# A change to a kernel

A Trainium2 kernel in Tile. Each change is traced through the code before it is run; then its result is given, and at the end why.

## The inputs

The reference program's inputs, by name, type and shape:

~~~text
L0_attn_a_hidden_states: float32 [2, 512, 512]
L0_attn_a_q_codes: int32 [512, 4096]
L0_attn_a_q_scales: float32 [4, 4096]
L0_attn_a_k_codes: int32 [512, 1024]
L0_attn_a_k_scales: float32 [4, 1024]
L0_attn_a_v_codes: int32 [512, 1024]
L0_attn_a_v_scales: float32 [4, 1024]
L0_attn_a_o_codes: int32 [4096, 512]
L0_attn_a_o_scales: float32 [32, 512]
L0_attn_b_Wq: float32 [512, 512]
L0_attn_b_Wk: float32 [512, 128]
L0_attn_b_Wv: float32 [512, 128]
L0_attn_b_Wo: float32 [512, 512]
L0_ffn_gate_w: float32 [8, 512]
L0_ffn_lora_A: float32 [8, 64, 512]
L0_ffn_lora_B: float32 [8, 512, 64]
~~~

## The kernel

This version passes the check below.

~~~python
from contextlib import ExitStack
import numpy as np
import concourse.bass as bass
import concourse.tile as tile
from concourse import mybir
from concourse.bass import ts
from concourse.masks import make_causal_mask, make_identity
from concourse._compat import with_exitstack
F32 = mybir.dt.float32
I32 = mybir.dt.int32
F32R = mybir.dt.float32r
AF = mybir.ActivationFunctionType
ALU = mybir.AluOpType
AX = mybir.AxisListType
PSUM = bass.MemoryType.PSUM
P = 128
B, S, DM = 2, 512, 512
NT = S // P
NC = DM // P
A_NH, A_NKV, A_HD = 32, 8, 128
A_G = A_NH // A_NKV
U = 512
B_NH, B_NKV, B_HD = 32, 8, 16
B_G = B_NH // B_NKV
STRIP = 32
NE, RANK = 8, 64
EPS = 1e-5
MASK = -1e30
@with_exitstack
def kernel_body(
    ctx: ExitStack,
    tc: tile.TileContext,
    x_in: bass.AP,
    q_codes: bass.AP,
    q_scales: bass.AP,
    k_codes: bass.AP,
    k_scales: bass.AP,
    v_codes: bass.AP,
    v_scales: bass.AP,
    o_codes: bass.AP,
    o_scales: bass.AP,
    wq_b: bass.AP,
    wkv_b: bass.AP,
    wo_b: bass.AP,
    gate_w: bass.AP,
    lora_a: bass.AP,
    lora_b: bass.AP,
    rope_a: bass.AP,
    rope_b: bass.AP,
    out: bass.AP,
):
    nc = tc.nc
    const = ctx.enter_context(tc.tile_pool(name="const", bufs=1))
    big = ctx.enter_context(tc.tile_pool(name="big", bufs=2))
    small = ctx.enter_context(tc.tile_pool(name="small", bufs=4))
    x = {}
    def load_x(which, b, pool, tag):
        xb = pool.tile([P, NT, DM], F32, tag=tag, name=f"x_{which}_{b}")
        for t in range(NT):
            nc.sync.dma_start(xb[:, t, :], x_in[b, ts(t, P), :])
            x[b, t] = xb[:, t, :]
    ident = const.tile([P, P], F32, tag="ident", name="ident")
    make_identity(nc, ident)
    mask = const.tile([P, P], F32, tag="mask", name="mask")
    make_causal_mask(nc, mask, MASK)
    tri = const.tile([P, S], F32, tag="tri", name="tri")
    nc.gpsimd.memset(tri[:, : S - P], 0.0)
    nc.gpsimd.tensor_copy(tri[:, S - P :], mask)
    eps = const.tile([P, 1], F32, tag="eps", name="eps")
    nc.gpsimd.memset(eps, EPS)
    root = const.tile([P, 1], F32, tag="root", name="root")
    nc.scalar.activation(root, eps, AF.Sqrt)
    order = const.tile([P, NE], F32, tag="order", name="order")
    for e in range(NE):
        nc.gpsimd.memset(order[:, e : e + 1], float(NE - e))
    def norm_transposed(b, which, pool, tag, take=None):
        var = small.tile([P, NT, 2], F32, tag="mv", name=f"mv_{which}_{b}")
        for t in range(NT):
            st = small.tile([P, 6], F32, tag="st", name=f"st_{which}_{b}_{t}")
            nc.vector.bn_stats(st, x[b, t])
            nc.vector.bn_aggr(var[:, t, :], st)
        std = small.tile([P, NT], F32, tag="std", name=f"std_{which}_{b}")
        nc.scalar.activation(std, var[:, :, 1], AF.Sqrt, bias=eps)
        rstd = small.tile([P, NT], F32, tag="rstd", name=f"rstd_{which}_{b}")
        nc.vector.reciprocal(rstd, std)
        xT = None if take else xtp.tile([P, NC, S], F32, tag="xnT", name=f"xnT_{which}_{b}")
        for t in range(NT):
            xn = x[b, t] if take else lnp.tile([P, DM], F32, tag="xn", name=f"xn_{which}_{b}_{t}")
            nc.vector.tensor_scalar(
                xn, x[b, t], var[:, t, 0:1], rstd[:, t : t + 1], ALU.subtract, ALU.mult
            )
            pt = pool.tile([P, NC, P], F32, tag=tag, name=f"pxT_{which}_{b}_{t}")
            for c in range(NC):
                nc.tensor.transpose(pt[:, c, :], xn[:, ts(c, P)], ident)
            if take:
                take(t, pt)
            else:
                nc.scalar.copy(xT[:, :, ts(t, P)], pt)
        return xT
    homes, banks, lora = {}, [], {}
    def place(kind, shape, name):
        if kind == "bank":
            pool, tag = banks[0]
            banks.append(banks.pop(0))
        else:
            pool, tag = homes[kind]
        return pool.tile(shape, F32, tag=tag, name=name)
    gw = const.tile([P, NC, STRIP], F32, tag="gw", name="gw")
    nc.gpsimd.memset(gw, 0.0)
    fold = const.tile([P, NE], F32, tag="fold", name="fold")
    nc.vector.tensor_reduce(
        fold, ident.rearrange("p (c e) -> p e c", e=STRIP)[:, :NE, :], AX.X, ALU.add
    )
    gate = ctx.enter_context(tc.tile_pool(name="gate", bufs=1))
    def load_lora(pool, tags):
        for k, src in (("a", lora_a), ("b", lora_b)):
            if k in tags:
                lora[k] = pool.tile([P, NC, DM], F32, tag=tags[k], name=f"lora_{k}")
                nc.sync.dma_start(lora[k], src.rearrange("(c p) n -> p c n", p=P))
    def halves(src, hi, lo):
        nc.scalar.copy(hi, src)
        nc.vector.tensor_tensor(lo, src, hi.bitcast(F32), ALU.subtract)
    MM = 0.9
    def norm_parts(b, which):
        var = small.tile([P, NT, 2], F32, tag="mv", name=f"mv_{which}_{b}")
        for t in range(NT):
            st = small.tile([P, 6], F32, tag="st", name=f"st_{which}_{b}_{t}")
            nc.vector.bn_stats(st, x[b, t])
            nc.vector.bn_aggr(var[:, t, :], st)
        std = small.tile([P, NT], F32, tag="std", name=f"std_{which}_{b}")
        nc.scalar.activation(std, var[:, :, 1], AF.Sqrt, bias=eps)
        rstd = small.tile([P, NT], F32, tag="rstd", name=f"rstd_{which}_{b}")
        nc.vector.reciprocal(rstd, std)
        yield 7.0
        xT = place("xT", [P, NC, S], f"xnT_{which}_{b}")
        for t in range(NT):
            xn = place("xn", [P, DM], f"xn_{which}_{b}_{t}")
            nc.vector.tensor_scalar(
                xn, x[b, t], var[:, t, 0:1], rstd[:, t : t + 1], ALU.subtract, ALU.mult
            )
            pt = place("bank", [P, NC, P], f"pxT_{which}_{b}_{t}")
            for c in range(NC):
                nc.tensor.transpose(pt[:, c, :], xn[:, ts(c, P)], ident)
            nc.scalar.copy(xT[:, :, ts(t, P)], pt)
            yield MM
        return xT
    def experts(b, which, store):
        xT = yield from norm_parts(b, which)
        nm = f"{which}_{b}"
        def st(tag, n=1):
            return gate.tile([P, NT, n], F32, tag=tag, name=f"{tag}_{nm}")
        def each(a):
            return a.to_broadcast([P, NT, NE])
        pg = place("bank", [P, S], f"pg_{nm}")
        for c in range(NC):
            nc.tensor.matmul(pg[ts(c, STRIP)], gw[:, c, :], xT[:, c, :], start=True, stop=True)
        shares = place("xn", [P, S], f"shares_{nm}")
        nc.scalar.copy(shares, pg)
        yield MM
        hT = place("hT", [P, NC, S], f"hT_{nm}")
        def ranks(er):
            ph = place("bank", [P, S], f"ph_{nm}_{er}")
            for c in range(NC):
                nc.tensor.matmul(
                    ph, lora["a"][:, c, ts(er, P)], xT[:, c, :], start=(c == 0), stop=(c == NC - 1)
                )
                if c == NC - 1:
                    nc.scalar.copy(hT[:, er, :], ph)
                yield MM
        yield from ranks(0)
        lg = place("bank", [P, NT, NE], f"lg_{nm}")
        for t in range(NT):
            nc.tensor.matmul(lg[:, t, :], shares[:, ts(t, P)], fold, start=True, stop=True)
        mx, pr, den, rden = st("gmx"), st("gp", NE), st("gden"), st("grden")
        nc.vector.tensor_reduce(mx, lg, AX.X, ALU.max)
        nc.vector.tensor_tensor(pr, lg, each(mx), ALU.subtract)
        nc.scalar.activation(pr, pr, AF.Exp)
        nc.vector.tensor_reduce(den, pr, AX.X, ALU.add)
        nc.vector.reciprocal(rden, den)
        nc.vector.tensor_tensor(pr, pr, each(rden), ALU.mult)
        yield MM
        best, hot = [], []
        left = pr
        for n in range(2):
            m, key, km, oh = st(f"m{n}"), st(f"key{n}", NE), st(f"km{n}"), st(f"oh{n}", NE)
            nc.vector.tensor_reduce(m, left, AX.X, ALU.max)
            nc.vector.tensor_tensor(key, left, each(m), ALU.is_equal)
            nc.vector.tensor_tensor(
                key, key, order.unsqueeze(1).to_broadcast([P, NT, NE]), ALU.mult
            )
            nc.vector.tensor_reduce(km, key, AX.X, ALU.max)
            nc.vector.tensor_tensor(oh, key, each(km), ALU.is_equal)
            best.append(m)
            hot.append(oh)
            if n == 0:
                left = st("left", NE)
                nc.vector.scalar_tensor_tensor(left, oh, -2.0, pr, ALU.mult, ALU.add)
        tot, rtot, w = st("tot"), st("rtot"), st("gw", NE)
        nc.vector.tensor_tensor(tot, best[0], best[1], ALU.add)
        nc.vector.reciprocal(rtot, tot)
        nc.vector.tensor_tensor(w, hot[0], hot[1], ALU.add)
        nc.vector.tensor_tensor(w, w, pr, ALU.mult)
        nc.vector.tensor_tensor(w, w, each(rtot), ALU.mult)
        for er in range(1, NC):
            yield from ranks(er)
        for t in range(NT):
            we = place("we", [P, NE, RANK], f"we_{nm}_{t}")
            nc.gpsimd.tensor_copy(we, w[:, t, :].unsqueeze(2).to_broadcast([P, NE, RANK]))
            wef = we.rearrange("p e r -> p (e r)")
            tp = place("bank", [P, NC, P], f"wT_{nm}_{t}")
            for er in range(NC):
                nc.tensor.transpose(tp[:, er, :], wef[:, ts(er, P)], ident)
            part = hT[:, :, ts(t, P)]
            nc.vector.tensor_tensor(part, part, tp, ALU.mult)
            yield MM
        for t in range(NT):
            py = place("bank", [P, DM], f"py_{nm}_{t}")
            for c in range(NC):
                nc.tensor.matmul(
                    py, hT[:, c, ts(t, P)], lora["b"][:, c, :], start=(c == 0), stop=(c == NC - 1)
                )
                if c == NC - 1:
                    nc.vector.tensor_tensor(x[b, t], x[b, t], py, ALU.add)
                    if store:
                        nc.sync.dma_start(out[b, ts(t, P), :], x[b, t])
                yield MM
    with ExitStack() as actx:
        xp = actx.enter_context(tc.tile_pool(name="xa", bufs=1))
        kvp = actx.enter_context(tc.tile_pool(name="kv", bufs=4))
        tabs = actx.enter_context(tc.tile_pool(name="tabs", bufs=1))
        rp = actx.enter_context(tc.tile_pool(name="rope", bufs=2))
        qtp = actx.enter_context(tc.tile_pool(name="qT", bufs=4))
        pp = actx.enter_context(tc.tile_pool(name="p", bufs=2))
        ptp = actx.enter_context(tc.tile_pool(name="pT", bufs=2))
        atp = actx.enter_context(tc.tile_pool(name="attnT", bufs=2))
        accp = actx.enter_context(tc.tile_pool(name="acc", bufs=1))
        wkvp = actx.enter_context(tc.tile_pool(name="wkv", bufs=2))
        wpool = actx.enter_context(tc.tile_pool(name="w", bufs=4))
        ps_tp = actx.enter_context(tc.tile_pool(name="ps_tp", bufs=2, space=PSUM))
        ps_o = actx.enter_context(tc.tile_pool(name="ps_o", bufs=2, space=PSUM))
        ps_mm = actx.enter_context(tc.tile_pool(name="ps_mm", bufs=2, space=PSUM))
        ps_sc = actx.enter_context(tc.tile_pool(name="ps_sc", bufs=2, space=PSUM))
        def own_scales(scales, rows, what):
            sc = rp.tile([P, P], F32, tag="own", name=f"rows_{what}")
            nc.sync.dma_start(sc[:rows], scales.rearrange("u (r d) -> (u r) d", d=P))
            tp = ps_o.tile([P, P], F32, tag="o", name=f"ps_s_{what}")
            nc.tensor.transpose(tp[:, :rows], sc[:rows], ident[:rows, :rows])
            own = tabs.tile([P, P], F32, tag=f"s{what}", name=f"s_{what}")
            nc.vector.tensor_copy(own[:, :rows], tp[:, :rows])
            return own
        def whole(codes, u, what, pool=wpool, gpsimd=False):
            cd = big.tile([P, NC * U], I32, tag="big", name=f"codes_{what}_{u}")
            nc.sync.dma_start(cd, codes[u])
            w = pool.tile([P, NC, U], F32R, tag="w", name=f"w_{what}_{u}")
            wf = w.rearrange("p c n -> p (c n)")
            if gpsimd:
                nc.gpsimd.tensor_scalar(wf, cd, -8.0, 1.0, ALU.add, ALU.mult)
            else:
                nc.scalar.activation(wf, cd, AF.Copy, bias=-8.0)
            return w
        wkv, xh, xl, own = {}, {}, {}, {}
        load_x("a", 0, ptp, "pT")
        own["k"] = own_scales(k_scales, 2 * 4 * NC, "k")
        wkv["k"] = whole(k_codes, 0, "k", wkvp, gpsimd=True)
        own["q"] = own_scales(q_scales, 8 * 4 * NC, "q")
        wq = {0: whole(q_codes, 0, "q")}
        load_x("a", 1, ptp, "pT")
        def two_parts(b):
            xh[b] = xp.tile([P, NC, S], F32R, tag=f"xh{b}", name=f"xh_{b}")
            xl[b] = xp.tile([P, NC, S], F32R, tag=f"xl{b}", name=f"xl_{b}")
            norm_transposed(
                b, "a", ps_tp, "tp",
                lambda t, pt: halves(pt, xh[b][:, :, ts(t, P)], xl[b][:, :, ts(t, P)]),
            )
        two_parts(0)
        tab = tabs.tile([P, 2, S], F32, tag="tab", name="tab")
        nc.sync.dma_start(tab, rope_a)
        own["v"] = own_scales(v_scales, 2 * 4 * NC, "v")
        wkv["v"] = whole(v_codes, 0, "v", wkvp, gpsimd=True)
        two_parts(1)
        so = own_scales(o_scales, A_NH * NC, "o")
        acc = {b: accp.tile([P, NC, S], F32, tag=f"acc{b}", name=f"acc_{b}") for b in range(B)}
        def projected(kind, w, u, h, b, nm):
            r = rp.tile([P, S], F32, tag=f"r{kind}", name=f"r_{nm}")
            for c in range(NC):
                ps = ps_mm.tile([P, S], F32, tag="mm", name=f"ps_{nm}_{c}")
                nc.tensor.matmul(ps, w[:, c, ts(h, A_HD)], xh[b][:, c, :], start=True, stop=False)
                nc.tensor.matmul(ps, w[:, c, ts(h, A_HD)], xl[b][:, c, :], start=False, stop=True)
                n = (u * NC + c) * 4 + h
                s = own[kind][:, n : n + 1]
                if c == 0:
                    nc.scalar.activation(r, ps, AF.Copy, scale=s)
                else:
                    nc.vector.scalar_tensor_tensor(r, ps, s, r, ALU.mult, ALU.add)
                yield
            return r
        def rotated(dst, kind, w, u, h, b, nm):
            r = yield from projected(kind, w, u, h, b, nm)
            rs = rp.tile([P, S], F32, tag=f"rs{kind}", name=f"rs_{nm}")
            nc.vector.tensor_tensor(rs[0:64], r[64:128], tab[64:128, 1, :], ALU.mult)
            nc.vector.tensor_tensor(rs[64:128], r[0:64], tab[0:64, 1, :], ALU.mult)
            nc.gpsimd.tensor_tensor(r, r, tab[:, 0, :], ALU.mult)
            nc.gpsimd.tensor_tensor(dst, r, rs, ALU.add)
            yield
        def values_of(dst, w, u, h, b, nm):
            r = yield from projected("v", w, u, h, b, nm)
            tp = ps_tp.tile([P, NT, P], F32, tag="tp", name=f"tp_{nm}")
            for t in range(NT):
                nc.tensor.transpose(tp[:, t, :], r[:, ts(t, P)], ident)
            nc.scalar.copy(dst, tp)
            yield
        def softmaxed(prs, qT, kT, nm):
            for i in range(NT):
                n = (i + 1) * P
                if i % 2 == 0:
                    den = small.tile([P, 2], F32, tag="den", name=f"den_{nm}_{i}")
                sc = ps_sc.tile([P, S], F32, tag="sc", name=f"sc_{nm}_{i}")
                nc.tensor.matmul(sc[:, :n], qT[:, ts(i, P)], kT[:, :n], start=True, stop=True)
                nmx = small.tile([P, 1], F32, tag="nmx", name=f"nmx_{nm}_{i}")
                nc.vector.tensor_tensor_reduce(
                    sc[:, :n], sc[:, :n], tri[:, S - n :], -(A_HD**-0.5), 3e38,
                    ALU.add, ALU.min, nmx,
                )
                pr = pp.tile([P, n], F32, tag=f"p{i}", name=f"p_{nm}_{i}")
                nc.scalar.activation(
                    pr, sc[:, :n], AF.Exp, bias=nmx, scale=-1.0,
                    accum_out=den[:, i % 2 : i % 2 + 1],
                )
                prs.append(pr)
                if i % 2:
                    rden = small.tile([P, 2], F32, tag="rden", name=f"rden_{nm}_{i}")
                    nc.vector.reciprocal(rden, den)
                    for j in (i - 1, i):
                        nc.gpsimd.tensor_scalar(
                            prs[j], prs[j], rden[:, j % 2 : j % 2 + 1], 1.0, ALU.mult, ALU.mult
                        )
                yield
        def weighted(ah, al, prs, v, nm):
            pT = ptp.tile([P, NT, S], F32, tag="pT", name=f"pT_{nm}")
            for i in range(NT):
                tp = ps_tp.tile([P, NT, P], F32, tag="tp", name=f"tp_{nm}_{i}")
                for j in range(i + 1):
                    nc.tensor.transpose(tp[:, j, :], prs[i][:, ts(j, P)], ident)
                nc.scalar.copy(pT[:, 0 : i + 1, ts(i, P)], tp[:, 0 : i + 1, :])
                yield
            av = ps_tp.tile([P, S], F32, tag="tp", name=f"av_{nm}")
            for j in range(NT):
                nc.tensor.matmul(
                    av[:, j * P :], v[:, j, :], pT[:, j, j * P :], start=(j == 0), stop=(j == NT - 1)
                )
            halves(av, ah, al)
            yield
        def output(w, h, head, b, ah, al, nm):
            for n in range(NC):
                ps = ps_o.tile([P, S], F32, tag="o", name=f"ps_o_{nm}_{n}")
                nc.tensor.matmul(ps, w[:, h, ts(n, P)], ah, start=True, stop=False)
                nc.tensor.matmul(ps, w[:, h, ts(n, P)], al, start=False, stop=True)
                s, to = so[:, head * NC + n : head * NC + n + 1], acc[b][:, n, :]
                if head == 0:
                    nc.scalar.activation(to, ps, AF.Copy, scale=s)
                elif n == 0:
                    part = rp.tile([P, S], F32, tag="part", name=f"part_{nm}")
                    nc.scalar.activation(part, ps, AF.Copy, scale=s)
                    nc.gpsimd.tensor_tensor(to, to, part, ALU.add)
                else:
                    nc.vector.scalar_tensor_tensor(to, ps, s, to, ALU.mult, ALU.add)
                yield
        def in_turn(*stages):
            stages = list(stages)
            while stages:
                stages = [st for st in stages if next(st, stages) is not stages]
        def added(b):
            for t in range(NT):
                tp = place("bank", [P, NC, P], f"px_{b}_{t}")
                for n in range(NC):
                    nc.tensor.transpose(tp[:, n, :], acc[b][:, n, ts(t, P)], ident)
                nc.vector.tensor_tensor(
                    x[b, t], x[b, t], tp.rearrange("p n f -> p (n f)"), ALU.add
                )
                yield
        def paired(stage):
            for _ in range(4):
                next(stage, None)
                next(stage, None)
                yield
        kTs, vs = {}, {}
        def keys_values(g):
            u, h = divmod(g, 4)
            if g == 4:
                wkv["k"] = whole(k_codes, u, "k", wkvp)
                wkv["v"] = whole(v_codes, u, "v", wkvp)
            for b in range(B):
                kTs[g, b] = kvp.tile([P, S], F32, tag="kT", name=f"kT_{g}_{b}")
                vs[g, b] = kvp.tile([P, NT, P], F32, tag="v", name=f"v_{g}_{b}")
                yield from rotated(kTs[g, b], "k", wkv["k"], u, h, b, f"k_{g}_{b}")
                yield from values_of(vs[g, b], wkv["v"], u, h, b, f"v_{g}_{b}")
        def chain(*stages):
            for stage in stages:
                yield from stage
        def some(stage, n):
            for _ in range(n):
                next(stage, None)
                yield
        more = keys_values(0)
        in_turn(some(more, 5))
        units = [(g, b, h) for g in range(A_NKV) for b in range(B) for h in range(A_G)]
        wo, qTs, prs, ats = {}, {}, {}, {}
        for n in range(len(units) + 4):
            turn = []
            def at(lag):
                if 0 <= n - lag < len(units):
                    g, b, h = units[n - lag]
                    return (g, b, h, f"{g}_{b}_{h}")
            if at(3):
                g, b, h, nm = at(3)
                ats[g, b, h] = [
                    atp.tile([P, S], F32R, tag=f"a{k}", name=f"a{k}_{nm}") for k in "hl"
                ]
                turn.append(weighted(*ats[g, b, h], prs.pop((g, b, h)), vs[g, b], nm))
            if at(0):
                g, b, h, nm = at(0)
                if (b, h) == (0, 0):
                    if g:
                        wq[g] = whole(q_codes, g, "q")
                    wo[g] = whole(o_codes, g, "o")
                    after = keys_values(g + 1) if g + 1 < A_NKV else iter(())
                    more = chain(more, after)
                qTs[g, b, h] = qtp.tile([P, S], F32, tag="qT", name=f"qT_{nm}")
                turn.append(rotated(qTs[g, b, h], "q", wq[g], g, h, b, f"q_{nm}"))
            if at(4):
                g, b, h, nm = at(4)
                turn.append(output(wo[g], h, g * A_G + h, b, *ats.pop((g, b, h)), nm))
            if at(2):
                g, b, h, nm = at(2)
                prs[g, b, h] = []
                turn.append(softmaxed(prs[g, b, h], qTs.pop((g, b, h)), kTs[g, b], nm))
            turn.append(some(more, 3 + (units[min(n, 63)][0] == 0)))
            if n == 60:
                nc.sync.dma_start(gw[:, :, :NE], gate_w)
                load_lora(wkvp, {"a": "w", "b": "w"})
                for b in range(B):
                    load_x("r", b, big, "big")
                homes.update(xT=(wpool, "w"), hT=(wpool, "w"), xn=(rp, "rq"), we=(rp, "rsq"))
                banks[:] = [(ps_mm, "mm"), (ps_sc, "sc")]
                early = chain(added(0), experts(0, "f1", False))
            if n >= 64:
                turn.append(paired(early))
            in_turn(*turn)
        in_turn(added(1), early)
    xtp = ctx.enter_context(tc.tile_pool(name="xnT", bufs=2))
    w2 = ctx.enter_context(tc.tile_pool(name="w2", bufs=1))
    load_lora(w2, {"a": "la"})
    wq2 = w2.tile([P, NC, DM], F32, tag="wq2", name="wq2")
    nc.sync.dma_start(wq2, wq_b.rearrange("(c p) n -> p c n", p=P))
    wkv2 = w2.tile([P, NC, 256], F32, tag="wkv2", name="wkv2")
    nc.sync.dma_start(wkv2, wkv_b.rearrange("(c p) n -> p c n", p=P))
    tabb = w2.tile([P, NT, 4, B_HD], F32, tag="tabb", name="tabb")
    nc.sync.dma_start(tabb, rope_b)
    load_lora(w2, {"b": "lb"})
    wo2 = w2.tile([P, NC, DM], F32, tag="wo2", name="wo2")
    for sp in range(4):
        for par in range(2):
            at = sp * STRIP + par * B_HD
            for kh in range(2):
                nc.sync.dma_start(
                    wo2[at : at + B_HD, 2 * kh : 2 * kh + 2, :],
                    wo_b.rearrange("(k s g r d) n -> k s r d g n", k=2, s=4, g=2, r=2)[kh, sp, par],
                )
    HALF = P // 2
    NQ = 5
    qs = [w2.tile([P, 2, S], F32, tag=f"qs{n}", name=f"qs_{n}") for n in range(NQ)]
    ks = [w2.tile([P, 4, S], F32, tag=f"ks{n}", name=f"ks_{n}") for n in range(2)]
    HM = HALF + 2
    mmp = [w2.tile([P, NT, HM], F32R, tag=f"mm{n}", name=f"mm_{n}") for n in range(2)]
    vpads = [
        w2.tile([P, NT, 2, 4, STRIP], F32, tag=f"vpad{n}", name=f"vpad_{n}") for n in range(B)
    ]
    for pad in (*ks, *qs, *vpads, *(mm.bitcast(F32) for mm in mmp)):
        nc.gpsimd.memset(pad, 0.0)
    for pad in ks:
        for sp in range(4):
            at = (1 - sp % 2) * HALF
            nc.gpsimd.memset(pad[at : at + 2, sp, :], -1.0)
    for pad in vpads:
        for t in range(NT):
            for kh in range(2):
                nc.gpsimd.memset(pad[:, t, kh, :, B_HD : B_HD + 1], 1.0)
    temps = ctx.enter_context(tc.tile_pool(name="temps", bufs=4))
    wep = ctx.enter_context(tc.tile_pool(name="we", bufs=2))
    bp = ctx.enter_context(tc.tile_pool(name="b", bufs=1))
    hp = ctx.enter_context(tc.tile_pool(name="hT", bufs=1))
    hlp = ctx.enter_context(tc.tile_pool(name="hl", bufs=1))
    dram = ctx.enter_context(tc.tile_pool(name="dram", bufs=2, space=bass.MemoryType.DRAM))
    ptp = ctx.enter_context(tc.tile_pool(name="pT2", bufs=6))
    ps_x = ctx.enter_context(tc.tile_pool(name="ps_x", bufs=5, space=PSUM))
    ps_n = ctx.enter_context(tc.tile_pool(name="ps_n", bufs=1, space=PSUM))
    ps_f = ctx.enter_context(tc.tile_pool(name="ps_f", bufs=2, space=PSUM))
    homes.update(xT=(xtp, "xnT"), xn=(temps, "t"), hT=(hp, "hT"), we=(wep, "we"))
    ALONE, BESIDE = [(ps_x, "x")], [(ps_f, "f")]
    banks[:] = ALONE
    def rope_heads(ps, nh, t, first, nm):
        hd = B_HD // 2
        src = ps.rearrange("p (h d) -> p h d", d=B_HD)
        rc = temps.tile([P, B_NH, B_HD], F32, tag="t", name=f"rc_{nm}")
        rs = temps.tile([P, B_NH, B_HD], F32, tag="t", name=f"rs_{nm}")
        cos, sin = tabb[:, t, first : first + 1, :], tabb[:, t, first + 1 : first + 2, :]
        nc.vector.tensor_tensor(rc[:, :nh], src, cos.to_broadcast([P, nh, B_HD]), ALU.mult)
        for to, of in ((0, hd), (hd, 0)):
            nc.vector.tensor_tensor(
                rs[:, :nh, to : to + hd],
                src[:, :, of : of + hd],
                sin[:, :, to : to + hd].to_broadcast([P, nh, hd]),
                ALU.mult,
            )
        turned = temps.tile([P, B_NH * B_HD], F32, tag="rot", name=f"rot_{nm}", bufs=2)
        nc.gpsimd.tensor_tensor(
            turned[:, : nh * B_HD].rearrange("p (b d h) -> p b h d", d=B_HD, h=B_NKV),
            rc[:, :nh].rearrange("p (b h) d -> p b h d", h=B_NKV),
            rs[:, :nh].rearrange("p (b h) d -> p b h d", h=B_NKV),
            ALU.add,
        )
        return turned
    qTs, khls = {}, {}
    def projections(b):
        xT = yield from norm_parts(b, "b")
        v = vpads[b]
        khl = khls[b] = bp.tile([P, 2, S], F32R, tag="khl", name=f"khl_{b}")
        def keys_turned(t, rk):
            tp = place("bank", [P, P], f"tpk_{b}_{t}")
            nc.tensor.transpose(tp, rk[:, :P], ident)
            halves(tp, khl[:, 0, ts(t, P)], khl[:, 1, ts(t, P)])
        old = None
        for t in range(NT):
            nm = f"b_{b}_{t}"
            pkv = place("bank", [P, DM], f"pkv_{nm}")
            for c in range(NC):
                nc.tensor.matmul(
                    pkv[:, :256], xT[:, c, ts(t, P)], wkv2[:, c, :], start=(c == 0), stop=(c == NC - 1)
                )
                if c == 1:
                    yield MM
            rk = rope_heads(pkv[:, 0:128], B_NKV, t, 0, f"k{nm}")
            for kh in range(2):
                nc.scalar.copy(
                    v[:, t, kh, :, :B_HD],
                    pkv[:, 128 + kh * 64 : 192 + kh * 64].rearrange("p (s d) -> p s d", d=B_HD),
                )
            if old:
                keys_turned(*old)
            old = t, rk
            yield MM
        qT = qTs[b] = bp.tile([P, NC, S], F32, tag=f"qT{b}", name=f"qT_{b}")
        def queries_turned(t, rq):
            tp = place("bank", [P, NC, P], f"tpq_{b}_{t}")
            for c in range(NC):
                nc.tensor.transpose(tp[:, c, :], rq[:, ts(c, P)], ident)
            nc.scalar.copy(qT[:, :, ts(t, P)], tp)
        for t in range(NT):
            nm = f"b_{b}_{t}"
            pq = place("bank", [P, DM], f"pq_{nm}")
            for c in range(NC):
                nc.tensor.matmul(
                    pq, xT[:, c, ts(t, P)], wq2[:, c, :], start=(c == 0), stop=(c == NC - 1)
                )
                if c == 0 and t == 0:
                    keys_turned(*old)
                if c == NC - 1:
                    rq = rope_heads(pq, B_NH, t, 2, f"q{nm}")
                yield MM
            if t:
                queries_turned(*old)
                yield 0.5
            old = t, rq
        yield 3 * MM
        queries_turned(*old)
    pairs = [
        (b, kh, g, pr) for b in range(B) for kh in range(2) for g in range(B_G) for pr in range(2)
    ]
    STEPS, LEAD, HELD = 3, 8, 1
    mms, nums, oNs, pTs = {}, {}, {}, {}
    dens = {}
    def spread(hl, nm, order):
        to = dram.tile([4, P, S], F32, tag=f"spread{nm[0]}", name=f"spread_{nm}")
        for twice in range(2):
            nc.sync.dma_start(
                to[order[twice]].rearrange("n r s -> r n s"), hl.bitcast(F32)
            )
        return to.rearrange("n (d h) s -> (n d) h s", h=B_NKV)
    kparts, qparts = {}, {}
    def keys_in(b, kh):
        if kh == 0:
            kparts[b] = spread(khls[b], f"k_{b}", (slice(0, 4, 2), slice(1, 4, 2)))
        for h in range(2):
            nc.sync.dma_start(
                ks[kh][ts(h, HALF), h : 4 : 2, :], kparts[b][:, kh * 4 + h : kh * 4 + 4 : 2, :]
            )
    def queries_halved(p):
        b, kh, g, _ = pairs[p]
        hl = hlp.tile([P, 2, S], F32R, tag="hl", name=f"hl_{p}")
        src = qTs[b][:, kh * 2 + g // 2, :]
        nc.scalar.copy(hl[:, 0, :], src)
        nc.gpsimd.tensor_tensor(hl[:, 1, :], src, hl[:, 0, :].bitcast(F32), ALU.subtract)
        to = spread(hl, f"q_{p}", (slice(0, 2), slice(2, 4)))
        for n in range(4):
            qparts[p + n] = to
    def queries_in(p):
        _, _, g, pr = pairs[p]
        of = qparts.pop(p)
        for h in range(2):
            nc.sync.dma_start(qs[p % NQ][ts(h, HALF), h, :], of[:, (g % 2) * 4 + pr * 2 + h, :])
    def maxima():
        for p, (b, kh, g, pr) in enumerate(pairs):
            q, k = qs[p % NQ].bitcast(F32R), ks[kh].bitcast(F32R)
            top = small.tile([P, NT, 2], F32, tag="top", name=f"top_{p}")
            for tiles in ((0, 1), (3,), (2,)):
                sc = [
                    ps_x.tile([P, S], F32, tag="x", name=f"sc_b_{p}_{tiles[0]}_{h}")
                    for h in range(2)
                ]
                parts, at = [], 0
                for i in tiles:
                    n = (i + 1) * P
                    parts += [(i, n, h, sc[h][:, at : at + n]) for h in range(2)]
                    at += n
                for i, n, h, part in parts:
                    rows = ts(h, HALF)
                    nc.tensor.matmul(
                        part, q[rows, h, ts(i, P)], k[rows, pr * 2 + h, :n], start=True, stop=True
                    )
                for i, n, h, part in parts:
                    nc.vector.tensor_tensor_reduce(
                        part, part, tri[:, S - n :], 1.0, -3e38, ALU.add, ALU.max,
                        top[:, i, h : h + 1],
                    )
                if tiles == (2,):
                    mm = mms[p] = mmp[p % len(mmp)]
                    for h in range(2):
                        at = (1 - h) * HALF
                        nc.gpsimd.tensor_copy(mm[:, :, at], top[:, :, h])
                        nc.gpsimd.tensor_tensor(
                            mm[:, :, at + 1], top[:, :, h], mm[:, :, at].bitcast(F32), ALU.subtract
                        )
                yield
    def maxima_in(p):
        mm = mms.pop(p).bitcast(F32)
        tp = ps_x.tile([P, S], F32, tag="x", name=f"tpm_{p}")
        for t in range(NT):
            nc.tensor.transpose(tp[:HM, ts(t, P)], mm[:, t, :], ident)
        for h in range(2):
            rows = slice((1 - h) * HALF, (1 - h) * HALF + 2)
            nc.scalar.copy(qs[p % NQ][rows, h, :].bitcast(F32R), tp[rows, :])
    due = []
    def probabilities():
        for p, (b, kh, g, pr) in enumerate(pairs):
            q, k = qs[p % NQ].bitcast(F32R), ks[kh].bitcast(F32R)
            for tiles in ((0,), (1,), (3, 2)):
                wide = sum(S - j * P for j in tiles)
                for h in range(2):
                    sp = pr * 2 + h
                    st = ps_x.tile([P, S], F32, tag="x", name=f"st_b_{p}_{tiles[0]}_{h}")
                    pT = ptp.tile(
                        [P, wide], F32, tag=f"pT{wide}", name=f"pT_b_{p}_{tiles[0]}_{h}",
                        bufs=5 if wide == S else 8,
                    )
                    at = 0
                    for j in tiles:
                        n = S - j * P
                        nc.tensor.matmul(
                            st[:, at : at + n], k[:, sp, ts(j, P)], q[:, h, j * P :],
                            start=True, stop=True,
                        )
                        pTs[b, kh, g, j, sp] = pT[:, at : at + n]
                        at += n
                    nc.scalar.activation(pT, st[:, :wide], AF.Exp)
                    diag = pT[:, : len(tiles) * P].rearrange("p (m n) -> p m n", n=P)
                    nc.gpsimd.affine_select(
                        diag, diag, [[0, len(tiles)], [1, P]], ALU.is_ge, 0.0,
                        base=0, channel_multiplier=-1,
                    )
                if pr == 1:
                    for j in sorted(tiles):
                        pT4 = [pTs.pop((b, kh, g, j, n)) for n in range(4)]
                        due.append(lambda a=(b, kh, g, j, pT4): weighted_b(*a))
                yield
    def weighted_b(b, kh, g, j, pT):
        first, last = j == 0, j == NT - 1
        if first:
            nums[b, kh, g] = ps_n.tile([P, S], F32, tag="num", name=f"num_b_{b}_{kh}_{g}")
        for sp in range(4):
            nc.tensor.matmul(
                nums[b, kh, g][ts(sp, STRIP), j * P :], vpads[b][:, j, kh, sp, :], pT[sp],
                start=first, stop=last,
            )
        if not last:
            return
        c, par = kh * 2 + g // 2, g % 2
        if par == 0:
            got = oNs[b, c] = bp.tile([P, S], F32, tag="oN", name=f"oN_b_{b}_{c}", bufs=6)
        else:
            got = temps.tile([P, S], F32, tag="t", name=f"o1_b_{b}_{c}")
        nc.scalar.copy(got, nums.pop((b, kh, g)))
        row, pair = (c % 2) * 2 + par, (b, kh)
        if row == 0:
            dens[pair] = bp.tile([P, S], F32, tag=f"dens{kh}", name=f"dens_b_{b}_{kh}")
            nc.gpsimd.memset(dens[pair], 1.0)
        nc.sync.dma_start(dens[pair][row:P:STRIP, :], got[B_HD:P:STRIP, :])
        if par == 1:
            for sp in range(4):
                at = sp * STRIP
                nc.sync.dma_start(oNs[b, c][at + B_HD : at + STRIP, :], got[at : at + B_HD, :])
        if row == 3:
            quotients.append(divided(b, kh))
    quotients, ready = [], set()
    def divided(b, kh):
        for _ in range(2):
            yield MM
        rden = temps.tile([P, S], F32, tag="t", name=f"rden_b_{b}_{kh}")
        for n in range(2):
            part = ts(n, S // 2)
            nc.vector.reciprocal(rden[:, part], dens[b, kh][:, part])
            yield MM
        for n in range(2):
            c = kh * 2 + n
            rb = temps.tile([P, S], F32, tag="t", name=f"rb_b_{b}_{c}")
            nc.vector.stream_shuffle(rb, rden, [n * 2 + par for par in range(2) for _ in range(B_HD)])
            yield MM
            nc.vector.tensor_tensor(oNs[b, c], oNs[b, c], rb, ALU.mult)
            ready.add((b, c))
    def output_b(b, cs):
        while not all((b, c) in ready for c in cs):
            yield MM
        for i in range(NT):
            po = place("bank", [P, DM], f"po_{b}_{i}_{cs[0]}")
            for c in cs:
                nc.tensor.matmul(
                    po, oNs[b, c][:, ts(i, P)], wo2[:, c, :], start=(c == cs[0]), stop=(c == cs[-1])
                )
                if c == cs[-1]:
                    nc.vector.tensor_tensor(x[b, i], x[b, i], po, ALU.add)
                yield MM
    def run(*stages):
        stages = list(stages)
        while stages:
            stages = [st for st in stages if next(st, stages) is not stages]
    def chain(*stages):
        for st in stages:
            yield from st
    def parts(stage, n):
        for _ in range(n):
            next(stage, None)
    later, now = experts(1, "f1", False), projections(0)
    parts(later, 6)
    while next(now, None) is not None:
        parts(now, 1)
        parts(later, 1)
    for kh in range(2):
        keys_in(0, kh)
    queries_halved(0)
    for p in range(2):
        queries_in(p)
    parts(later, 14)
    ms, ps = maxima(), probabilities()
    total = len(pairs) * STEPS
    half = total // 2
    banks[:] = BESIDE
    side = chain(later, projections(1))
    pace, left, col = 1.05, 0.0, 0.0
    for step in range(total + LEAD):
        with tc.manual_schedule(engines={mybir.EngineType.PE}):
            if step == half - 8:
                run(side)
                keys_in(1, 0)
            if step == half - 4:
                side = output_b(0, (0, 1))
                pace, left = 0.38, 0.0
            if step == half + LEAD:
                keys_in(1, 1)
            if step == half + LEAD + 10:
                side = chain(side, output_b(0, (2, 3)), experts(0, "f2", True))
                pace, left = 1.05, 0.0
            if step == total - 6:
                side = chain(output_b(1, (0, 1)), side)
                pace, left = 1.5, 0.0
            quotients[:] = [q for q in quotients if next(q, None) is not None]
            p, at = divmod(step + 4, STEPS)
            if at == 0 and p % 4 == 3 and p + 1 < len(pairs):
                queries_halved(p + 1)
            if at == 0 and 2 <= p < len(pairs):
                queries_in(p)
            p, at = divmod(step - 4, STEPS)
            if at == 0 and 0 <= p < len(pairs):
                maxima_in(p)
            if LEAD <= step:
                next(ps)
            if step < total:
                next(ms)
            col += 2 / 3
            while col >= 1:
                col -= 1
                if len(due) > HELD:
                    due.pop(0)()
            left += pace
            while left > 0:
                got = next(side, None)
                if got is None:
                    left = 0.0
                else:
                    left -= got
    banks[:] = ALONE
    while due:
        due.pop(0)()
    run(*quotients)
    parts(side, 6)
    run(output_b(1, (2, 3)))
    run(side, experts(1, "f2", True))
def _rope_a():
    f4 = np.float32
    inv = (f4(1.0) / f4(10000.0) ** (np.arange(0, A_HD, 2, dtype=f4) / f4(A_HD))).astype(f4)
    f = np.arange(S, dtype=f4)[:, None] * inv[None, :]
    cos, sin = np.cos(f.astype(np.float64)).T, np.sin(f.astype(np.float64)).T
    c, s = np.concatenate([cos, cos]), np.concatenate([sin, -sin])
    return np.ascontiguousarray(np.stack([c, s], axis=1).astype(f4))
def _rope_b():
    f4 = np.float32
    theta, factor, hi, lo, length = f4(500000.0), f4(32.0), f4(4.0), f4(1.0), f4(1024.0)
    idx = np.arange(0, B_HD, 2, dtype=f4) / f4(B_HD)
    freq = (f4(1.0 / (2.0 * np.pi)) * theta ** (-idx)).astype(f4)
    low, high = f4(1.0 / 1024.0), f4(4.0 / 1024.0)
    scaled = np.where(freq < low, freq / factor, freq)
    smooth = np.clip((length * freq - lo) / (hi - lo), f4(0.0), f4(1.0))
    mid = (f4(1.0) - smooth) * (freq / factor) + smooth * freq
    freq = np.where((freq >= low) & (freq <= high), mid, scaled).astype(f4)
    phase = (f4(2.0 * np.pi) * np.arange(S, dtype=f4))[:, None] * freq[None, :]
    cos, sin = np.cos(phase.astype(np.float64)), np.sin(phase.astype(np.float64))
    c, s = np.concatenate([cos, cos], axis=1), np.concatenate([-sin, sin], axis=1)
    scale = B_HD**-0.5
    tab = np.stack([c, s, c * scale, s * scale], axis=1).astype(f4)
    return np.ascontiguousarray(tab.reshape(NT, P, 4, B_HD).transpose(1, 0, 2, 3))
def _codes_in(codes, split):
    a = codes.reshape(NC, P, -1, U)
    if split:
        a = a.reshape(NC, P, -1, 4, A_HD // 2, 2).swapaxes(4, 5)
    return a.reshape(NC, P, -1, U).transpose(2, 1, 0, 3).reshape(-1, P, NC * U)
def _scales_in(scales, split):
    a = scales
    if split:
        a = a.reshape(NC, -1, 4, A_HD // 2, 2).swapaxes(3, 4)
    return a.reshape(NC, -1, U).transpose(1, 0, 2).reshape(-1, NC * U)
def kernel(**inputs):
    import concourse.bacc as _bacc
    from concourse.bass_utils import run_bass_kernel_spmd as _run
    a = {name: np.asarray(v) for name, v in inputs.items()}
    pa, pb, pf = "L0_attn_a_", "L0_attn_b_", "L0_ffn_"
    laid = {"x": a[pa + "hidden_states"]}
    for w in "qkv":
        laid[w + "_codes"] = _codes_in(a[f"{pa}{w}_codes"], w != "v")
        laid[w + "_scales"] = _scales_in(a[f"{pa}{w}_scales"], w != "v")
    laid["o_codes"] = (
        a[pa + "o_codes"].reshape(A_NKV, A_G, P, DM).transpose(0, 2, 1, 3).reshape(A_NKV, P, A_G * DM)
    )
    laid["o_scales"] = a[pa + "o_scales"].reshape(A_NKV, A_G * DM)
    laid["wq_b"] = (
        a[pb + "Wq"].reshape(DM, 2, 4, B_G, B_HD).transpose(0, 1, 3, 2, 4).reshape(DM, DM)
    )
    laid["wkv_b"] = np.concatenate([a[pb + "Wk"], a[pb + "Wv"]], axis=1)
    laid["wo_b"] = a[pb + "Wo"]
    laid["gate_w"] = a[pf + "gate_w"].reshape(NE, NC, P).transpose(2, 1, 0)
    laid["lora_a"] = a[pf + "lora_A"].reshape(NE * RANK, DM).T
    laid["lora_b"] = a[pf + "lora_B"].transpose(0, 2, 1).reshape(NE * RANK, DM)
    laid["rope_a"] = _rope_a()
    laid["rope_b"] = _rope_b()
    nc = _bacc.Bacc("TRN2", target_bir_lowering=False, num_devices=1)
    arrays, args = {}, []
    for name, v in laid.items():
        v = np.ascontiguousarray(v)
        arrays[f"in_{name}_dram"] = v
        args.append(
            nc.dram_tensor(
                f"in_{name}_dram", v.shape, mybir.dt.from_np(v.dtype), kind="ExternalInput"
            ).ap()
        )
    args.append(nc.dram_tensor("out_0_dram", (B, S, DM), F32, kind="ExternalOutput").ap())
    with tile.TileContext(nc) as tc:
        kernel_body(tc, *args)
    r = _run(nc, [arrays], core_ids=[0])
    return r.results[0]["out_0_dram"]
~~~

## The check

Each version is built for the chip and then run in the instruction-level simulator with its race detector on. The run must end, and the outputs must be finite and agree with the reference within bounds. A version can fail by a data race, a semaphore race, a deadlock, NaN or inf, wrong values, a read of memory that it has not written, or a refusal by the build. The simulator fills memory that was never written with NaN and refuses most reads of bytes that still belong to an earlier tile. Tile gives a tile its slot at its first write; tiles of one tag take their slots in the order in which the code first writes them, while other ready work may be reordered; a deadlock over slots is found when the kernel is built.

## Change 1, to the kernel above

~~~diff
--- before.py
+++ after.py
@@ -466,11 +466,10 @@
                     wo2[at : at + B_HD, 2 * kh : 2 * kh + 2, :],
                     wo_b.rearrange("(k s g r d) n -> k s r d g n", k=2, s=4, g=2, r=2)[kh, sp, par],
                 )
-    HALF = P // 2
+    HALF, HM = P // 2, P // 2 + 2
     NQ = 5
     qs = [w2.tile([P, 2, S], F32, tag=f"qs{n}", name=f"qs_{n}") for n in range(NQ)]
     ks = [w2.tile([P, 4, S], F32, tag=f"ks{n}", name=f"ks_{n}") for n in range(2)]
-    HM = HALF + 2
     mmp = [w2.tile([P, NT, HM], F32R, tag=f"mm{n}", name=f"mm_{n}") for n in range(2)]
     vpads = [
         w2.tile([P, NT, 2, 4, STRIP], F32, tag=f"vpad{n}", name=f"vpad_{n}") for n in range(B)
@@ -576,7 +575,7 @@
     pairs = [
         (b, kh, g, pr) for b in range(B) for kh in range(2) for g in range(B_G) for pr in range(2)
     ]
-    STEPS, LEAD, HELD = 3, 8, 1
+    LEAD = 2
     mms, nums, oNs, pTs = {}, {}, {}, {}
     dens = {}
     def spread(hl, nm, order):
@@ -612,35 +611,42 @@
         for p, (b, kh, g, pr) in enumerate(pairs):
             q, k = qs[p % NQ].bitcast(F32R), ks[kh].bitcast(F32R)
             top = small.tile([P, NT, 2], F32, tag="top", name=f"top_{p}")
-            for tiles in ((0, 1), (3,), (2,)):
-                sc = [
-                    ps_x.tile([P, S], F32, tag="x", name=f"sc_b_{p}_{tiles[0]}_{h}")
-                    for h in range(2)
-                ]
-                parts, at = [], 0
-                for i in tiles:
-                    n = (i + 1) * P
-                    parts += [(i, n, h, sc[h][:, at : at + n]) for h in range(2)]
-                    at += n
-                for i, n, h, part in parts:
-                    rows = ts(h, HALF)
-                    nc.tensor.matmul(
-                        part, q[rows, h, ts(i, P)], k[rows, pr * 2 + h, :n], start=True, stop=True
-                    )
-                for i, n, h, part in parts:
-                    nc.vector.tensor_tensor_reduce(
-                        part, part, tri[:, S - n :], 1.0, -3e38, ALU.add, ALU.max,
-                        top[:, i, h : h + 1],
-                    )
-                if tiles == (2,):
-                    mm = mms[p] = mmp[p % len(mmp)]
-                    for h in range(2):
-                        at = (1 - h) * HALF
-                        nc.gpsimd.tensor_copy(mm[:, :, at], top[:, :, h])
-                        nc.gpsimd.tensor_tensor(
-                            mm[:, :, at + 1], top[:, :, h], mm[:, :, at].bitcast(F32), ALU.subtract
-                        )
-                yield
+            two = [ps_x.tile([P, S], F32, tag="x", name=f"sc_b_{p}_2_{h}") for h in range(2)]
+            three = [ps_x.tile([P, S], F32, tag="x", name=f"sc_b_{p}_3_{h}") for h in range(2)]
+            one = ps_x.tile([P, 2, 256], F32, tag="x", name=f"sc_b_{p}_1")
+            def scores(i, h):
+                n = (i + 1) * P
+                part = (two[h][:, 384:], one[:, h, :], two[h][:, :384], three[h])[i]
+                rows = ts(h, HALF)
+                mm = nc.tensor.matmul(
+                    part, q[rows, h, ts(i, P)], k[rows, pr * 2 + h, :n], start=True, stop=True
+                )
+                parts.append((i, n, h, part))
+                return mm.ins
+            parts = []
+            first = scores(1, 0)
+            for i in (2, 0, 3):
+                scores(i, 1)
+                scores(i, 0)
+            tc.add_manual_dep(
+                scores(1, 1),
+                first.name,
+                mybir.DependencyInfo(mybir.DependencyClass.Sync, mybir.DependencyReason.DATA),
+                reason="one bank",
+            )
+            parts.append(parts.pop(0))
+            for i, n, h, part in parts:
+                nc.vector.tensor_tensor_reduce(
+                    part, part, tri[:, S - n :], 1.0, -3e38, ALU.add, ALU.max, top[:, i, h : h + 1]
+                )
+            mm = mms[p] = mmp[p % len(mmp)]
+            for h in range(2):
+                at = (1 - h) * HALF
+                nc.gpsimd.tensor_copy(mm[:, :, at], top[:, :, h])
+                nc.gpsimd.tensor_tensor(
+                    mm[:, :, at + 1], top[:, :, h], mm[:, :, at].bitcast(F32), ALU.subtract
+                )
+            yield
     def maxima_in(p):
         mm = mms.pop(p).bitcast(F32)
         tp = ps_x.tile([P, S], F32, tag="x", name=f"tpm_{p}")
@@ -680,7 +686,7 @@
                 if pr == 1:
                     for j in sorted(tiles):
                         pT4 = [pTs.pop((b, kh, g, j, n)) for n in range(4)]
-                        due.append(lambda a=(b, kh, g, j, pT4): weighted_b(*a))
+                        due.append((p + LEAD + 1, (b, kh, g, j, pT4)))
                 yield
     def weighted_b(b, kh, g, j, pT):
         first, last = j == 0, j == NT - 1
@@ -756,59 +762,59 @@
     for kh in range(2):
         keys_in(0, kh)
     queries_halved(0)
-    for p in range(2):
+    for p in range(3):
         queries_in(p)
     parts(later, 14)
     ms, ps = maxima(), probabilities()
-    total = len(pairs) * STEPS
+    total = len(pairs)
     half = total // 2
     banks[:] = BESIDE
     side = chain(later, projections(1))
-    pace, left, col = 1.05, 0.0, 0.0
-    for step in range(total + LEAD):
+    pace, left = 3.2, 0.0
+    def fill(share):
+        nonlocal left
+        left += pace * share
+        while left > 0:
+            got = next(side, None)
+            if got is None:
+                left = 0.0
+            else:
+                left -= got
+    for n in range(total + LEAD):
         with tc.manual_schedule(engines={mybir.EngineType.PE}):
-            if step == half - 8:
+            if n == half - 3:
                 run(side)
                 keys_in(1, 0)
-            if step == half - 4:
+            if n == half - 1:
                 side = output_b(0, (0, 1))
-                pace, left = 0.38, 0.0
-            if step == half + LEAD:
+                pace, left = 1.2, 0.0
+            if n == half + LEAD:
                 keys_in(1, 1)
-            if step == half + LEAD + 10:
+            if n == half + LEAD + 4:
                 side = chain(side, output_b(0, (2, 3)), experts(0, "f2", True))
-                pace, left = 1.05, 0.0
-            if step == total - 6:
+                pace, left = 3.2, 0.0
+            if n == total - 2:
                 side = chain(output_b(1, (0, 1)), side)
-                pace, left = 1.5, 0.0
-            quotients[:] = [q for q in quotients if next(q, None) is not None]
-            p, at = divmod(step + 4, STEPS)
-            if at == 0 and p % 4 == 3 and p + 1 < len(pairs):
-                queries_halved(p + 1)
-            if at == 0 and 2 <= p < len(pairs):
-                queries_in(p)
-            p, at = divmod(step - 4, STEPS)
-            if at == 0 and 0 <= p < len(pairs):
-                maxima_in(p)
-            if LEAD <= step:
-                next(ps)
-            if step < total:
+                pace, left = 4.5, 0.0
+            for _ in range(3):
+                quotients[:] = [q for q in quotients if next(q, None) is not None]
+            if n % 4 == 1 and n + 3 < total:
+                queries_halved(n + 3)
+            if 0 < n and n + 2 < total:
+                queries_in(n + 2)
+            if n < total:
                 next(ms)
-            col += 2 / 3
-            while col >= 1:
-                col -= 1
-                if len(due) > HELD:
-                    due.pop(0)()
-            left += pace
-            while left > 0:
-                got = next(side, None)
-                if got is None:
-                    left = 0.0
-                else:
-                    left -= got
+            while due and due[0][0] <= n:
+                weighted_b(*due.pop(0)[1])
+            for part in range(3):
+                fill(1 / 3)
+                if part == 2 and 1 <= n <= total:
+                    maxima_in(n - 1)
+                if LEAD <= n:
+                    next(ps)
     banks[:] = ALONE
     while due:
-        due.pop(0)()
+        weighted_b(*due.pop(0)[1])
     run(*quotients)
     parts(side, 6)
     run(output_b(1, (2, 3)))
~~~

### Trace

1. Hunks, in order.
 - `HALF, HM = P // 2, P // 2 + 2`: 64 and 66, as before.
 - `LEAD = 2`; `STEPS` and `HELD` go.
 - `maxima()`: one yield per pair instead of three; five `ps_x` tiles (`two[0..1]`, `three[0..1]`, `one`), eight matmuls, one manual dependency, eight reduces, then the `mmp` writes.
 - `probabilities()`: `due` now holds `(p + LEAD + 1, args)`.
 - Main loop: counts pairs (`total = 32`, `half = 16`, n = 0..33), three `queries_in` calls before it, a new `fill`, new pace figures, new places for `queries_halved`, `queries_in`, `maxima_in` and `weighted_b`.
 - Tail: `weighted_b(*due.pop(0)[1])`.

2. Names. `STEPS`, `HELD` and `col` have no remaining use. `fill` declares `nonlocal left`, and `left` is a local of `kernel_body`. In `maxima`, `parts = []` is bound before the first `scores` call, and the inner `mm` is local to `scores`. The names resolve.

3. Do the score slices fit their banks? `two[h]` holds i=2 in columns 0..383 and i=0 in 384..511. `one` is `[P, 2, 256]` F32, 2048 bytes, with h=0 in the first 1 KiB and h=1 in the second. `three[h]` is 512 columns. The widths equal n = 128, 256, 384, 512, and `tri[:, S - n :]` matches. Each reduce takes one PSUM and one SBUF input. All matmuls have start and stop set, so clearing a bank's written bits loses no partial sum.

4. Does `one` receive two row tiles at once? `rows = ts(h, HALF)` puts h=0 on array rows 0..63 and h=1 on 64..127, and both write `one`. The Trainium skill's PSUM page says different row tiles must not write one bank at the same time and leaves the ordering to software, so queue order is not enough. The code has `first = scores(1, 0)`, six other matmuls, then `tc.add_manual_dep(scores(1, 1), first.name, ... DependencyClass.Sync ...)`. The edge runs from the dependent instruction to its predecessor, the same direction in which `issue_after` adds edges to `ins` from later instructions. As a Sync edge, it makes the second write wait for the first's completion. Every other score bank sees only one h. Row-tile safety rests on this edge.

5. Can the DVE read a bank while PE writes it? Every reduce is traced after all eight matmuls. Same-bank tracking orders a reduce of `two[1]` behind both i=2 and i=0. `parts.append(parts.pop(0))` moves (1,0) last; `one` is read after (1,1) either way. No overlap remains.

6. Can five `x` slots lock up? Within each trip's `manual_schedule` region PE follows code order. At n, `maxima` takes all five, waiting on the ACT reads of trip n-1's `st` banks. Those exps need `pT` slots. For odd p, processed at n=p+2, the live set is four 512-wide and eight 384-wide tiles, against 5 and 8. The entries are due at n=p+3, where the loop pops all four before any new `st` matmul. For p=1, exps run at n=3, due is 4, and p=2's `pT` comes later at n=4. The prior group's tiles were released before the current group began. The maxima banks drain by DVE reduces needing only already issued matmuls. No cycle.

7. The `qs` ring, NQ=5. At n the live pairs are n-2 (probabilities) to n+2 (`queries_in`), five residues. n=2: probabilities 0 use slot 0, and the write goes to pair 4, slot 4. n=3 writes pair 5 into slot 0, whose last reads were traced at n=2. Pairs 0..2 are loaded first, pair 3 at n=1, pair 31 at n=29. `maxima_in(n-1)` runs at n=1..32, and probabilities of that pair begin at n+1. `mmp` alternates: trip n overwrites the buffer read by `maxima_in(n-2)` at n-1.

8. Query and key sources. `queries_halved(4)` is at n=1, before `queries_in(4)` at n=2; the last is 28 at n=25. DRAM `spread`: the third write is at n=5, and spread 0 is last read by `queries_in(3)` at n=1. `queries_halved(16)` at n=13 follows `run(side)` in that trip, so `qTs[1]` exists. `keys_in(1, 0)` at n=13 overwrites `ks[0]`, last used for p=7 at n=9. `keys_in(1, 1)` at n=18 overwrites `ks[1]`, last used for p=15 at n=17; p=24 needs it at n=24.

9. Quotients and outputs. p=7 is due at n=10; `divided` needs seven advances, three per trip from n=11, and finishes at n=13; `output_b(0, (0, 1))` starts at n=15. The kh=1 quotient ends at n=21, its output begins at 22. For b=1, kh=0: due 26, done at 29, output at 30. `oN` has six slots; the seventh, c=2 of b=1, is first written at n=28, and `output_b(0, (0, 1))`, 7.2 units at 1.2 per trip, is through by about n=21. p=31 carries 34, beyond the loop, and is flushed by the tail.

10. Does the slower side work deadlock `hT`, bufs=1? Trips 22..29 give 25.6 units and 30..33 give 18. `experts(0, "f2")` then has about 17 yields left, and 11 after `parts(side, 6)`. In the last `run`, `experts(1, "f2")` first writes `hT` at its tenth advance, possibly one round before the final `py` matmul reads the old `hT`. That write is an ACT copy; the remaining PE matmul goes into an already allocated `py` and does not wait on the copy. It runs, releases `hT`, and the copy follows. The suspicion closes.

11. Do `temps` "t" slots jam around `rden`? It is held from its first reciprocal to the second shuffle, about one trip. Of the other users, `xn`, `rc`, `rs` and `o1` release through their own readers, none waiting on `rden`. Three slots keep turning.

12. Weighing. The ring, key, slot and tail counts close on every trip. The riskiest new access is the h=1 write into `one`, closed by the Sync edge in `tc.add_manual_dep`; the residual doubt is how the builder realises that same-engine edge. The forecast is a pass.

Verdict before the run: it passes the check (chance of passing: 77 in 100).

### Result

The version failed with a data race.

~~~text
PsumBankConflict: PSUM bank conflict (core 0): PE WRITE(sc_b_1_1_8506) and the earlier PE WRITE(sc_b_1_1_8506) both use PSUM bank 1, partitions 0-31, and nothing orders them: the earlier instruction is PE instruction #2783 and engine PE is only synchronized with PE instructions through #2780. PSUM collision: two Tensor Engine matmuls from different row tiles (stationary operands at SBUF partitions 0 and 64, tiling mode 64x128) write the same PSUM bank quadrant (partitions 0-127 and 0-127) without ordering. The PE array runs different row tiles of one tiling mode concurrently; on trn2 this is NRT error 1004 (PSUM_COLLISION) at 4 or more fp32 columns per matmul and silently wrong sums at 1-2 columns.
Prior Instruction I-8507 :  PE Matmult wait:S[DVE_49]>=1260 out=[dt.float32@sc_b_1_1_8506_set:[[512, 128], [1, 256]]] in=[dt.float32r@ks_0_7999_set+1024:[[2048, 64], [1, 256]], dt.float32r@qs_1_7995_set+128:[[1024, 64], [1, 128]]] start_tensor_calc=True stop_tensor_calc=True tile_size=(64, 128) tile_position=(0, 0) 
Current Instruction I-8514 :  PE Matmult out=[dt.float32@sc_b_1_1_8506_set+256:[[512, 128], [1, 256]]] in=[dt.float32r@ks_0_7999_set+132608:[[2048, 64], [1, 256]], dt.float32r@qs_1_7995_set+66176:[[1024, 64], [1, 128]]] start_tensor_calc=True stop_tensor_calc=True tile_size=(64, 128) tile_position=(64, 0)  update:S[PE_49]++1
~~~

## Trying a fix

Step 4 named the hazard but took the edge as its cure. In `sc_b_1_1`, I-8507 is `scores(1, 0)`, row tile 0; I-8514 is `scores(1, 1)`, row tile 64, at column 256 of the same bank. I-8507 is PE instruction #2783, and PE is known to have finished only through #2780. I-8514 shows no wait, so the same-engine edge from `tc.add_manual_dep(` gave no completion wait here; queue order alone does not separate row tiles. The change set this off by giving both halves one `one` tile. A repair can put a real wait between the writes. Reducing the h=0 half before tracing the h=1 matmul supplies one through DVE and keeps five banks. `two[h]` and `three[h]` each see a single row tile and need nothing.

~~~diff
--- before.py
+++ after.py
@@ -625,19 +625,18 @@
                 return mm.ins
             parts = []
-            first = scores(1, 0)
+            def reduced():
+                while parts:
+                    i, n, h, part = parts.pop(0)
+                    nc.vector.tensor_tensor_reduce(
+                        part, part, tri[:, S - n :], 1.0, -3e38, ALU.add, ALU.max,
+                        top[:, i, h : h + 1],
+                    )
+            scores(1, 0)
+            reduced()
             for i in (2, 0, 3):
                 scores(i, 1)
                 scores(i, 0)
-            tc.add_manual_dep(
-                scores(1, 1),
-                first.name,
-                mybir.DependencyInfo(mybir.DependencyClass.Sync, mybir.DependencyReason.DATA),
-                reason="one bank",
-            )
-            parts.append(parts.pop(0))
-            for i, n, h, part in parts:
-                nc.vector.tensor_tensor_reduce(
-                    part, part, tri[:, S - n :], 1.0, -3e38, ALU.add, ALU.max, top[:, i, h : h + 1]
-                )
+            scores(1, 1)
+            reduced()
             mm = mms[p] = mmp[p % len(mmp)]
             for h in range(2):
~~~

The first reduce waits for `scores(1, 0)`, and `scores(1, 1)` must wait for that reduce because Tile serializes two engines on one bank of a tensor, disjoint columns included. Six matmuls still stand between. The first reduce needs only an issued matmul, so no cycle over the five `x` slots forms; the eight reduces and their outputs stay the same. The remaining risk is a later fault that this early stop hid, in the `qs` ring. A pass is likely. Chance of passing: 88 in 100.

The patched version passed the check.

The pass fits the cause: with the h=0 reduce between the two writes, the check finds them ordered. This cures the fault, though the patched version was not run on a chip. The run does not show why the manual edge gave no wait. Given up is some freedom of overlap: `scores(1, 1)` now waits for a DVE reduce as well as for the first matmul. The five `x` tiles and one yield per pair stay.

## Why change 1 failed

The rule is on the Trainium skill's PSUM page: different row tiles may not write one bank at the same time, and software must order them. Tile gives two TensorE accesses to one bank of one tile queue order and no more. Before the change `sc = [... for h in range(2)]` gave each h its own bank.

On a chip (not run) a simultaneous write would raise error 1004 at 256 columns. Six matmuls stand between the two writes, so whether they overlap is unclear.

The trace in hindsight. Step 4 had the right rule, then closed the question wrongly: "As a Sync edge, it makes the second write wait for the first's completion." Nothing printed supports that. The step cites `issue_after` for the edge's direction; that call does not occur in the kernel and adds NoSync edges, so it says nothing about a wait.

What should have kept the question open is that both ends of the edge are PE instructions. A DVE access to the same bank, traced between them, brings a wait that Tile generates itself; the patched version relies on this. Separate banks, the form of the passing kernel, would avoid the need.

Step 12 repeats the error where it calls the h=1 write "closed by the Sync edge". It named the doubt about the same-engine edge but still forecast a pass at 77 in 100. The slot argument of step 6 holds: the patched version still takes five `x` tiles per pair, and it was built without a deadlock.

To carry over. To carry over, when a change packs matmuls from different row tiles into one PSUM bank, do not count a manual dependency between two PE instructions as a completion wait; check that each row tile has its own bank or that a semaphore wait or an explicit drain really stands between the writes.
